# A change to a kernel

A Trainium2 kernel in raw Bass. Each change is traced through the code before it is run; then its result is given, and at the end why.

## The inputs

The reference program's inputs, by name, type and shape:

~~~text
x: float32 [8, 128, 256]
ctx_2048: float32 [8, 128, 256]
L0_attn_W_in: float32 [768, 256]
L0_attn_b_in: float32 [768]
L0_attn_W_out: float32 [256, 256]
L0_attn_b_out: float32 [256]
L0_xattn_W_fc: float32 [256, 256]
L0_xattn_b_fc: float32 [256]
L0_xattn_W_q: float32 [256, 256]
L0_xattn_b_q: float32 [256]
L0_xattn_W_k: float32 [256, 256]
L0_xattn_b_k: float32 [256]
L0_xattn_W_v: float32 [256, 256, 1, 1]
L0_xattn_b_v: float32 [256]
L0_ffn_gate_weight: float32 [64, 256]
L0_ffn_gate_up_weights: float32 [64, 256, 192]
L0_ffn_down_weights: float32 [64, 96, 256]
L1_attn_Wq: float32 [256, 256]
L1_attn_bq: float32 [256]
L1_attn_Wk: float32 [256, 256]
L1_attn_bk: float32 [256]
L1_attn_Wv: float32 [256, 256]
L1_attn_bv: float32 [256]
L1_attn_Wg: float32 [256, 256]
L1_attn_bg: float32 [256]
L1_attn_Wo: float32 [256, 256]
L1_attn_bo: float32 [256]
L1_xattn_Wq: float32 [512, 256]
L1_xattn_Wk: float32 [256, 64]
L1_xattn_Wv: float32 [256, 64]
L1_xattn_Wsk: float32 [256, 64]
L1_xattn_Wsv: float32 [256, 64]
L1_xattn_Wo: float32 [256, 256]
L1_ffn_router_weight: float32 [8, 256]
L1_ffn_gate_up_proj: float32 [8, 352, 256]
L1_ffn_down_proj: float32 [8, 256, 176]
L1_ffn_sh_gate_w: float32 [704, 256]
L1_ffn_sh_up_w: float32 [704, 256]
L1_ffn_sh_down_w: float32 [256, 704]
L1_ffn_shared_gate_w: float32 [1, 256]
~~~

## The kernel

This version passes the check below. Parts that the changes do not touch are left out, as marked.

~~~python
from contextlib import ExitStack
import numpy as np
import concourse.bass as bass
from concourse import mybir
F32 = mybir.dt.float32
F32R = mybir.dt.float32r
BF16 = mybir.dt.bfloat16
ALU = mybir.AluOpType
ACT = mybir.ActivationFunctionType
AX = mybir.AxisListType
P = 128
B = 8
T = B * P
D = 256
C = D // P
VW = 32
DH0, H0 = 16, 16
DH1, KV1, G1 = 8, 8, 4
HALF = 512
EPS = 1e-5
E0, I0, TOP0 = 64, 96, 8
E1, I1, TOP1 = 8, 176, 2
ISH = 704
UNITS_OF = {"C": E0 * I0, "F": E1 * I1 + ISH}
BLOCKS = {L: -(-n // P) for L, n in UNITS_OF.items()}
RUN = {"C": 32, "F": 16}
KR = 100
SENT = -3.0e38
def build(nc, a, out):
    ctx = ExitStack()
    with ctx:
        def sb(name, shape, dt=F32):
            return ctx.enter_context(nc.sbuf_tensor(name, shape, dt))
        sems = {}
        def S(name):
            if name not in sems:
                sems[name] = ctx.enter_context(nc.semaphore(name))
            return sems[name]
# ... lines 39 to 57 left out
        W = {}
        XT = const("A", "x_t")
        X = const("A", "x_rows")
# ... lines 61 to 64 left out
        CTXT = const("B", "ctx_t")
# ... lines 66 to 105 left out
        rr = e[1][:, 512:1024]
        rn = pT[0][:, 0:512]
        re = pT[0][:, 512:1024]
        f = [sb(f"f{u}", [P, 2 * D]) for u in range(2)]
        gx = refT[0][:, :, :].rearrange("p c q -> p (c q)")
        eg = [supT[u][:, :, :].rearrange("p c q -> p (c q)") for u in range(2)]
        qfT = qT[0]
# ... lines 113 to 132 left out
        XH, XL = (shared[0][:, k * C * T:(k + 1) * C * T].rearrange("p (c t) -> p c t", c=C) for k in range(2))
        WCOLS = C * 2 * P + D
        NW = 4
# ... lines 136 to 146 left out
        combine = {L: nc.dram_tensor(f"combine_{L}", [BLOCKS[L] * P // RUN[L], T], F32).ap() for L in "CF"}
        shared_row = nc.dram_tensor("shared_row", [1, T], F32).ap()
        ps = ctx.enter_context(nc.psum_tensor("ps", [P, 8, HALF], F32))
        SLOT = [ps[:, 2 * s:2 * s + 2, :] for s in range(2)]
        PT = [ps[:, 4 + s, :] for s in range(2)]
        OB = ps[:, 6, :]
        MB = ps[:, 7, :]
        Y = ps[:, 0:4, :]
        GU = [[ps[:, 4 + 2 * t + s, :] for s in range(2)] for t in range(2)]
# ... lines 156 to 162 left out
        ATTN = ("A", "B", "D", "E")
        UNITS = {"A": 2, "B": 2, "E": 8, "D": 0}
        ORDER = "ABCDEF"
        def nb(L, n):
            return ORDER.index(L) * B + n
# ... lines 168 to 171 left out
        BEFORE = {"B": "A", "C": "B", "D": "C", "E": "D", "F": "E"}
        NEXT_IS_MOE = ("B", "E")
        OTN = {"A": 1, "B": 1, "E": 2}
        def loaded(eng, layer):
            eng.wait_ge(S(f"{layer}_loaded"), 16 * len(loads[layer]))
        def settle(eng):
            eng.sem_inc(S("settled"), 1)
        def before_done(eng, L):
            if L in BEFORE:
                p = BEFORE[L]
                eng.wait_ge(S("xt"), nb(L, 1))
                eng.wait_ge(S("xrow"), nb(L, 2))
                if p in NEXT_IS_MOE:
                    eng.wait_ge(S(f"{p}_xl"), 1)
                    eng.wait_ge(S(f"{p}_cT"), 2 if p == "B" else 1)
        def two_layers(eng, part, L, M):
            def loop(turn):
                with eng.Fori(0, B // 2 - 1) as j:
                    turn(j * 2 + 2, 0, True, True, True)
                    turn(j * 2 + 3, 1, True, True, True)
            turn = part(eng, L)
            turn(0, 0, True, False, False)
            turn(1, 1, True, True, False)
            loop(turn)
            turn(B, 0, False, True, True)
            then = part(eng, M)
            then(0, 0, True, False, False)
            turn(B + 1, 1, False, False, True)
            then(1, 1, True, True, False)
            loop(then)
            then(B, 0, False, True, True)
            then(B + 1, 1, False, False, True)
        def first(i):
            return isinstance(i, int) and i == 0
        block = ctx.enter_context(nc.Block())
# ... lines 207 to 291 left out
        def pe_attention(pe, L):
            U = UNITS[L]
# ... lines 294 to 314 left out
            def project(i, s):
                pe.wait_ge(S(f"{L}_xs"), i + 1)
                if L == "B" or not first(i):
                    pe.wait_ge(S("sub"), nu(L, i * 2 + 1))
                sl = SLOT[(s + 1) % 2]
                if L == "A":
                    pe_T(pe, sl[:, 0, 0:D], W[L, "wq"], xs[s])
                    pe_T(pe, sl[:, 0, D:2 * D], W[L, "wk"], xs[s]).then_inc(S("A_qkps"), 1)
                if L == "B":
                    pe_T(pe, sl[:, 0, 0:D], W[L, "wfc"], xs[s])
                    pe_T(pe, sl[:, 0, D:2 * D], W[L, "wfc"], cs[s]).then_inc(S("B_fcps"), 1)
# ... lines 326 to 386 left out
            def transposes(b, n):
                g = b * U + n
                pe.wait_ge(S("exp"), nu(L, g + 1))
                for h, (free, done) in enumerate((("pca", "tra"), ("pcb", "trb"))):
                    pe.wait_ge(S(free), nu(L, g + 1))
                    for q in range(4):
                        at = (q * 2 + h) * P if L == "E" else (h * 4 + q) * P
                        mm = pe.transpose(PT[h][:, q * P:(q + 1) * P], e[n % 2][:, at:at + P], ident[:, :])
                    mm.then_inc(S(done), 1)
# ... lines 396 to 420 left out
            def out_rows(c, r):
                pe.wait_ge(S("ot"), {"A": 0, "B": B, "E": 2 * B}[L] + c * OTN[L] + r + 1)
                if r == 0:
                    pe.wait_ge(S("xt"), nb(L, c + 1))
                else:
                    pe.wait_ge(S(f"{L}_an"), c * 2 + 1)
                for k in range(4):
                    mm = pe.transpose(MB[:, k * P:(k + 1) * P], oT[:, r, k * P:(k + 1) * P], ident[:, :])
                mm.then_inc(S(f"{L}_otr"), 1)
            def out_T(c):
                if L == "D":
                    pe.wait_ge(S("xt"), nb(L, c + 1))
                pe.wait_ge(S(f"{L}_an"), (c + 1) * (2 if L == "E" else 1))
                for k in range(C):
                    mm = pe.transpose(MB[:, k * P:(k + 1) * P], an[:, k * P:(k + 1) * P], ident[:, :])
                mm.then_inc(S(f"{L}_atr"), 1)
            def out_project(c):
                pe.wait_ge(S(f"{L}_at"), c + 1)
                pe_rows(pe, MB[:, D:2 * D], W[L, "wo"], aT).then_inc(S("y"), 1)
            def ref_rows(c, s):
                pe.wait_ge(S("B_an"), c + 1)
                for k in range(C):
                    mm = pe.transpose(MB[:, D + k * P:D + (k + 1) * P], refT[s][:, k, :], ident[:, :])
                mm.then_inc(S("y"), 1)
            def x_T(c, s):
                pe.wait_ge(S("xn"), nb(L, c + 1))
                for k in range(C):
                    mm = pe.transpose(MB[:, k * P:(k + 1) * P], xn[s][:, k * P:(k + 1) * P], ident[:, :])
                mm.then_inc(S("xtr"), 1)
            def linear_project(i, s):
                pe.wait_ge(S("D_xs"), i + 1)
                if not first(i):
                    pe.wait_ge(S("D_qk"), i)
                    pe.wait_ge(S("D_gx"), i)
                    pe.wait_ge(S("D_v"), i)
                pe_rows(pe, ps[:, 0, :], W[L, "wqk"], xs[s]).then_inc(S("D_qkps"), 1)
                pe_rows(pe, ps[:, 1, 0:D], W[L, "wg"], xs[s]).then_inc(S("D_gps"), 1)
                pe_rows(pe, ps[:, 2, :], W[L, "wv"], xs[s]).then_inc(S("D_vps"), 1)
            def linear_sums(b, u):
                pe.wait_ge(S("D_f"), b + 1)
                for c in range(C):
                    mm = pe.transpose(ps[:, 3, c * P:(c + 1) * P], f[u][:, c * P:(c + 1) * P], ident[:, :])
                mm.then_inc(S("D_qfps"), 1)
                pe.wait_ge(S("D_v"), b + 1)
                for n, rows in enumerate((P // 2, P)):
                    for c in range(C):
                        mm = pe.matmul(ps[:, 4 + n, c * D:(c + 1) * D], f[u][0:rows, D + c * P:D + (c + 1) * P],
                                       v[u][0:rows, c * D:(c + 1) * D], start=True, stop=True)
                mm.then_inc(S("D_gmps"), 1)
            def linear_out(b):
                pe.wait_ge(S("D_qf"), b + 1)
                pe.wait_ge(S("D_gm"), b * 2 + 2)
                for n in range(2):
                    r = 64 * n
                    for c in range(C):
                        mm = pe.matmul(ps[r:r + 64, 6, c * D:(c + 1) * D], qfT[:, c, r:r + 64],
                                       gm[:, n, c * D:(c + 1) * D], start=True, stop=True,
                                       tile_position=(0, r))
                mm.then_inc(S("D_num"), 1)
            def turn_two(i, s, p, c, f):
                if c:
                    scores(i - 1, s, 0, p)
                if f:
                    out_rows(i - 2, 0)
                if c:
                    scores(i - 1, s, 1, p)
                if f and L == "B":
                    ref_rows(i - 2, s)
                if f and L == "A":
                    out_T(i - 2)
                if p:
                    project(i, s)
                if f and L == "A":
                    out_project(i - 2)
                if p and L == "A":
                    project2(i, s)
                if c:
                    transposes(i - 1, 0)
                if p and L == "B":
                    project2(i, s)
                if c:
                    transposes(i - 1, 1)
                    values(i - 1, s, 0)
                    values(i - 1, s, 1)
                if f:
                    x_T(i - 2, s)
            def turn_groups(i, s, p, c, f):
                for n in range(U):
                    if c:
                        scores(i - 1, s, n, p)
                    if n < 2 and f:
                        transposes(i - 2, n + U - 2)
                    if n >= 2 and c:
                        transposes(i - 1, n - 2)
                    if n == 5 and p:
                        queries(i, s, 1)
                        project2(i, s)
                    if n < 3 and f:
                        values(i - 2, 1 - s, n + U - 3)
                    if n >= 3 and c:
                        values(i - 1, s, n - 3)
                    if n == 4 and p:
                        queries(i, s, 0)
                    if f and n in (1, 3):
                        out_rows(i - 2, n // 2)
                    if f and n == 5:
                        out_T(i - 2)
                    if f and n == 6:
                        out_project(i - 2)
                    if f and n == 7:
                        x_T(i - 2, s)
            def turn_linear(i, s, p, c, f):
                if f:
                    out_T(i - 2)
                if c:
                    linear_sums(i - 1, 1 - s)
                if f:
                    out_project(i - 2)
                if c:
                    linear_out(i - 1)
                if p:
                    linear_project(i, s)
                if f:
                    x_T(i - 2, s)
            return {"A": turn_two, "B": turn_two, "D": turn_linear, "E": turn_groups}[L]
        def pe_router(pe, L):
            w = 16 if L == "E" else E0
            pe.wait_ge(S("xt"), nb(L, B + 1))
# ... lines 549 to 613 left out
                    mm.then_inc(S("xtr"), 1)
        @block.tensor
        def _(pe):
            two_layers(pe, pe_attention, "A", "B")
            pe_router(pe, "B")
            pe_moe(pe, "C")
            two_layers(pe, pe_attention, "D", "E")
            pe_router(pe, "E")
            pe_moe(pe, "F")
        def act_x(act, L, b, bank):
            act.wait_ge(S("xtr"), nb(L, b + 1))
            act.activation(XT[:, :, tok(b)], bank[:, 0:D].rearrange("p (c q) -> p c q", c=C), ACT.Copy)\
               .then_inc(S("xt"), 1)
        def act_attention(act, L):
            U = UNITS[L]
            scale = 0.25 if L != "E" else float(1.0 / np.sqrt(np.float32(DH1)))
            loaded(act, L)
            if L == "D":
                before_done(act, L)
            def relu(i, s):
                act.wait_ge(S("B_fcps"), i + 1)
                for n, dst in enumerate((refT, supT)):
                    for c in range(C):
                        at = n * D + c * P
                        act.activation(dst[s][:, c, :], SLOT[(s + 1) % 2][:, 0, at:at + P], ACT.Relu,
                                       bias=W[L, "bfc"][:, c:c + 1]).then_inc(S("B_fc"), 1)
            def queries(i, s):
                act.wait_ge(S(f"{L}_qkps"), i + 1)
                for c in range(C):
                    act.activation(qT[s][:, c, :], SLOT[(s + 1) % 2][:, 0 if L == "A" else 1, c * P:(c + 1) * P],
                                   ACT.Identity, bias=W[L, "bq"][:, c:c + 1]).then_inc(S(f"{L}_q"), 1)
            def high_queries(i, s):
                act.wait_ge(S("E_qps"), i + 1)
                if not first(i):
                    act.wait_ge(S("E_qm"), i * 2)
                act.activation(qh[:, :], SLOT[s][0:64, 0, :], ACT.Copy).then_inc(S("E_qh"), 1)
            def high_keys_and_values(i, s):
                act.wait_ge(S("E_vps"), i + 3)
                act.wait_ge(S("E_vone"), 2)
                act.activation(v[s][:, :].rearrange("p (h w) -> p h w", w=VW)[:, :, 0:DH1],
                               SLOT[s][:, 1, D:D + P].rearrange("p (h w) -> p h w", w=DH1), ACT.Copy)\
                   .then_inc(S("E_v"), 1)
                act.activation(kh[:, :], SLOT[s][0:64, 1, 0:2 * P], ACT.Copy).then_inc(S("E_kh"), 1)
            def masks(i, s):
                act.wait_ge(S(f"E_qst{s}"), i * 48 + 96 - 48 * s)
                for g in range(4):
                    ins = act.activation(qm[s][0:96, 4 + g].rearrange("p j q -> p (j q)"), qst[1][0:96, :].bitcast(F32),
                                         ACT.Copy, scale=gmask[:, g:g + 1])
                ins.then_inc(S("E_qma"), 1)
            def exps(b, n):
                act.wait_ge(S("sub"), nu(L, b * U + n + 3))
                act.activation(e[n % 2][:, :], e[n % 2][:, :], ACT.Exp, scale=scale).then_inc(S("exp"), 1)
            def copies(b, n):
                g = b * U + n
                act.wait_ge(S("pv"), nu(L, g + 1))
                for h, (ready, done) in enumerate((("tra", "pca"), ("trb", "pcb"))):
                    act.wait_ge(S(ready), nu(L, g + 1 + 2 * h))
                    act.activation(pT[n % 2][:, h * HALF:(h + 1) * HALF], PT[h], ACT.Copy).then_inc(S(done), 1)
            def outputs(b, r):
                act.wait_ge(S("pv"), nu(L, b * U + (r + 1) * U // OTN[L] + 2))
                act.activation(oT[:, r, :], OB, ACT.Copy).then_inc(S("ot"), 1)
            def out_T(c):
                act.wait_ge(S(f"{L}_atr"), c + 1)
                act.activation(aT[:, :, :].rearrange("p c q -> p (c q)"), MB[:, 0:D], ACT.Copy)\
                   .then_inc(S(f"{L}_at"), 1)
            def turn_two(i, s, p, c, f):
                if c:
                    exps(i - 1, 0)
                if f and L == "A":
                    out_T(i - 2)
                if c:
                    exps(i - 1, 1)
                if p and L == "B":
                    relu(i, s)
                if p and L == "A":
                    queries(i, s)
                if c:
                    copies(i - 1, 0)
                if p and L == "B":
                    queries(i, s)
                if c:
                    copies(i - 1, 1)
                    outputs(i - 1, 0)
                if f:
                    act_x(act, L, i - 2, MB)
            def turn_groups(i, s, p, c, f):
                for n in range(U):
                    if n == 7 and c:
                        outputs(i - 1, 0)
                    if n < 2 and f:
                        copies(i - 2, n + U - 2)
                    if n >= 2 and c:
                        copies(i - 1, n - 2)
                    if n == 2 and f:
                        outputs(i - 2, 1)
                    if n == 7 and p:
                        masks(i, s)
                    if c:
                        exps(i - 1, n)
                    if n == 5 and p:
                        high_queries(i, s)
                        high_keys_and_values(i, s)
                    if f and n == 5:
                        out_T(i - 2)
                    if f and n == 7:
                        act_x(act, L, i - 2, MB)
            def turn_linear(i, s, p, c, f):
                if f:
                    out_T(i - 2)
                if c:
                    act.wait_ge(S("D_qfps"), i)
                    act.activation(qfT[:, :, :].rearrange("p c q -> p (c q)"), ps[:, 3, 0:D], ACT.Copy)\
                       .then_inc(S("D_qf"), 1)
                if p:
                    act.wait_ge(S("D_gx"), i + 1)
                    act.activation(eg[s][:, :], gx[:, :], ACT.Exp, scale=-1.0).then_inc(S("D_eg"), 1)
                    act.wait_ge(S("D_rr"), i + 1)
                    act.activation(rn[:, :], rr[:, :], ACT.Relu, scale=-1.0).then_inc(S("D_rn"), 1)
                    act.wait_ge(S("D_rn"), i + 1)
                    act.activation(re[:, :], rn[:, :], ACT.Exp, scale=-1.0).then_inc(S("D_re"), 1)
                if f:
                    act_x(act, L, i - 2, MB)
            return {"A": turn_two, "B": turn_two, "D": turn_linear, "E": turn_groups}[L]
        def act_router(act, L):
            n_e = E0 if L == "B" else E1
            act.wait_ge(S("xt"), nb(L, B + 1))
            act.activation(XH[:, :, :], XT[:, :, :], ACT.Copy).then_inc(S(f"{L}_xh"), 1)
            act.wait_ge(S(f"{L}_lgm"), 1)
            act.activation(ex[:, 0:B * n_e], ex[:, 0:B * n_e], ACT.Exp).then_inc(S(f"{L}_ex"), 1)
            if L == "E":
                act.activation(sg[:, :], lg[:, 0:B * 16].rearrange("p (b n) -> p b n", n=16)[:, :, 15], ACT.Exp,
                               scale=-1.0).then_inc(S("E_sg"), 1)
            w = 16 if L == "E" else E0
            act.wait_ge(S(f"{L}_cps"), 2)
# ... lines 748 to 754 left out
        def act_moe(act, L):
            n = BLOCKS[L]
            before_done(act, L)
            def step(x, t):
# ... lines 759 to 763 left out
                if not first(x):
                    act.wait_ge(S(f"{L}_down"), x * 2 + t - 1)
                act.activation(ah[t][:, :], a2[t], ACT.Copy).then_inc(S("ah"), 1)
            for t in range(2):
                step(0, t)
# ... lines 769 to 781 left out
                           .then_inc(S("xt"), 2)
        @block.scalar
        def _(act):
            two_layers(act, act_attention, "A", "B")
            act_router(act, "B")
            act_moe(act, "C")
            two_layers(act, act_attention, "D", "E")
            act_router(act, "E")
            act_moe(act, "F")
        def dve_stats(dve, L, b, u):
# ... lines 792 to 795 left out
            dve.bn_aggr(agg[u][:, :], stats[:, :]).then_inc(S("agg"), 1)
        def dve_x(dve, L, b, u):
            dve.wait_ge(S("rstd"), nb(L, b + 1))
            dve.wait_ge(S("xrow"), nb(L, b + 1))
            dve.tensor_scalar(xn[u][:, :], z[u][:, :], agg[u][:, 0:1], rstd[u][:, :], ALU.subtract, ALU.mult)\
               .then_inc(S("xn"), 1)
        def dve_attention(dve, L):
            U = UNITS[L]
            loaded(dve, L)
            if L == "D":
                before_done(dve, L)
            def keys(i, s):
                dve.wait_ge(S(f"{L}_q"), i * 2 + 2)
                for c in range(C):
                    at = D + c * P
                    dve.scalar_tensor_tensor(kbd[s][:, c], bc(SLOT[(s + 1) % 2][:, 0 if L == "A" else 1, at:at + P], 1, 8),
                                             W[L, "bk"][:, c:c + 1], bc(hmask[:, :], 2, P), ALU.add, ALU.mult)\
                       .then_inc(S(f"{L}_kbd"), 1)
            def low_parts(i, s):
                for x, high, low, src in (("q", qh, ql, SLOT[s][0:64, 0, :]), ("k", kh, kl, SLOT[s][0:64, 1, 0:2 * P])):
                    dve.wait_ge(S(f"E_{x}h"), i + 1)
                    if x == "q" and not first(i):
                        dve.wait_ge(S("E_qma"), i)
                        dve.wait_ge(S("E_qm"), i * 2)
                    dve.tensor_tensor(low[:, :], src, high[:, :].bitcast(F32), ALU.subtract).then_inc(S(f"E_{x}l"), 1)
            def masks(i, s):
                dve.wait_ge(S(f"E_qst{s}"), i * 48 + 96 - 48 * s)
                for g in (0, 2):
                    dve.tensor_tensor(qm[s][0:96, g:g + 2].rearrange("p g j q -> p g (j q)"),
                                      bc(qst[0][0:96, :].bitcast(F32), 1, 2), bc(gmask[:, g:g + 2], 2, HALF),
                                      ALU.mult).then_inc(S("E_qm"), 1)
            def values(i, s):
                src = SLOT[(s + 1) % 2][:, 1 if L == "A" else 0, :]
                dve.wait_ge(S(f"{L}_vps"), i + 3)
                ones = W[L, "bv"] if L == "A" else W[L, "ones_v"]
                dve.tensor_tensor(v[s][:, :], src, ones[:, :], ALU.add).then_inc(S(f"{L}_v"), 1)
# ... lines 832 to 871 left out
            def linear_in(i, s):
# ... lines 873 to 888 left out
                dve.wait_ge(S("D_rb"), i * 2 + 2)
                dve.tensor_tensor(rr[:, :], ra[:, :], rb[:, :], ALU.add).then_inc(S("D_rr"), 1)
            def linear_features(i, s):
                dve.wait_ge(S("D_re"), i + 1)
                dve.scalar_tensor_tensor(f[s][:, :], rr[:, :], 0.0, re[:, :], ALU.max, ALU.add)\
                    .then_inc(S("D_f"), 1)
            def linear_masks(b):
                dve.wait_ge(S("D_gmps"), b + 1)
                for n in range(2):
                    dve.tensor_tensor(gm[:, n, :], ps[:, 4 + n, :], W[L, "blocks"][:, :], ALU.mult)\
                        .then_inc(S("D_gm"), 1)
            def linear_out(b, u):
                dve.wait_ge(S("D_num"), b + 1)
                num = ps[:, 6, :].rearrange("p (h w) -> p h w", w=VW)
                dve.tensor_scalar(den[:, :], num[:, :, DH0], 1e-6, None, ALU.add).then_inc(S("D_den"), 1)
                dve.wait_ge(S("D_den"), b + 1)
                dve.wait_ge(S("D_eg"), b + 1)
                dve.scalar_tensor_tensor(d2[:, :].rearrange("p (h w) -> p h w", w=DH0),
                                         eg[u][:, :].rearrange("p (h w) -> p h w", w=DH0), 1.0,
# ... lines 908 to 910 left out
                dve.wait_ge(S("D_r2"), b + 1)
                dve.tensor_tensor(an[:, :].rearrange("p (h w) -> p h w", w=DH0), num[:, :, 0:DH0],
                                  r2[:, :].rearrange("p (h w) -> p h w", w=DH0), ALU.mult).then_inc(S("D_an"), 1)
            def turn_two(i, s, p, c, f):
                if c:
                    unit(i - 1, s, 0)
                if f:
                    normalize(i - 2, 0)
                if c:
                    unit(i - 1, s, 1)
                if f:
                    residual(i - 2, s)
                if p:
                    keys(i, s)
                if f:
                    dve_x(dve, L, i - 2, s)
                if p:
                    values(i, s)
            def turn_groups(i, s, p, c, f):
                for n in range(U):
                    if c:
                        unit(i - 1, s, n)
                    if f and n in (1, 4):
                        normalize(i - 2, n // 3)
                    if p and n == 5:
                        low_parts(i, s)
                    if f and n == 6:
                        residual(i - 2, s)
                    if f and n == 7:
                        dve_x(dve, L, i - 2, s)
                    if p and n == 7:
                        masks(i, s)
            def turn_linear(i, s, p, c, f):
                if c:
                    linear_masks(i - 1)
                if f:
                    residual(i - 2, s)
                if c:
                    linear_out(i - 1, 1 - s)
                if p:
                    linear_in(i, s)
                if f:
                    dve_x(dve, L, i - 2, s)
                if p:
                    linear_features(i, s)
            if L == "E":
                for u in range(2):
                    dve.tensor_copy(v[u][:, :], W[L, "ones_v"][:, :]).then_inc(S("E_vone"), 1)
            return {"A": turn_two, "B": turn_two, "D": turn_linear, "E": turn_groups}[L]
        def dve_router(dve, L):
            n_e, k = (E0, TOP0) if L == "B" else (E1, TOP1)
            w = 16 if L == "E" else E0
# ... lines 963 to 966 left out
            done = [0]
            def then(ins):
                done[0] += 1
                ins.then_inc(rt, 1)
                dve.wait_ge(rt, done[0])
# ... lines 972 to 1044 left out
        @block.vector
        def _(dve):
            dve.memset(zero16[:, :], 0.0).then_inc(S("zero16"), 1)
            two_layers(dve, dve_attention, "A", "B")
            dve_router(dve, "B")
            dve_moe(dve, "C")
            two_layers(dve, dve_attention, "D", "E")
            dve_router(dve, "E")
            dve_moe(dve, "F")
        def newton(pool, L, b, n, var, tmp, y):
            st = S("newton")
            v_, p_, t0, t1, t2 = (tmp[:, k] for k in range(5))
            def then(ins, k):
                ins.then_inc(st, n)
                pool.wait_ge(st, nb(L, b) * 5 + n * k)
                if not isinstance(b, int):
                    settle(pool)
# ... lines 1062 to 1066 left out
            pool.tensor_tensor(y, t2, p_, ALU.mult).then_inc(S("rstd"), n)
        def pool_rstd(pool, L, b, u):
            pool.wait_ge(S("agg"), nb(L, b + 1))
            settle(pool)
            newton(pool, L, b, 1, agg[u][:, 1:2], newton8[:, :, 0:1], rstd[u][:, :])
        def pool_keep(pool, L, b, u):
            pool.wait_ge(S("xn"), nb(L, b + 1))
            settle(pool)
            pool.tensor_copy(X[:, bass.ds(b, 1), :].rearrange("p b d -> p (b d)"), xn[u][:, :])\
                .then_inc(S("xrow"), 1)
        def pool_attention(pool, L):
# ... lines 1078 to 1088 left out
            def stage(i, s):
                pool.wait_ge(S(f"{L}_vps"), i + 1)
                settle(pool)
                if L in ("B", "E"):
                    pool.wait_ge(S("xt"), nb(BEFORE[L], i + 2))
                    settle(pool)
                if L in ("B", "E"):
                    pool.tensor_copy(cs[s][:, :, :], CTXT[:, :, tok(i)])
                pool.tensor_copy(xs[s][:, :, :], XT[:, :, tok(i)]).then_inc(S(f"{L}_xs"), 1)
            def residual(c):
                pool.wait_ge(S("z"), nb(L, c + 1))
                settle(pool)
                if L in ("B", "E"):
                    pool.wait_ge(S("xrow"), nb(BEFORE[L], c + 3))
                    settle(pool)
                row = X[:, bass.ds(c, 1), :].rearrange("p b d -> p (b d)")
                bias = {"A": "bo", "B": "bv", "D": "bo"}.get(L)
                if bias:
                    pool.tensor_tensor(xb[:, :], row, W[L, bias][:, :], ALU.add).then_inc(S("xb"), 1)
                else:
                    pool.tensor_copy(xb[:, :], row).then_inc(S("xb"), 1)
            def rotary(i):
                pool.wait_ge(S("D_qk"), i + 1)
                pool.tensor_tensor(ra[:, :], qk[:, :], W[L, "cos"][:, :], ALU.mult).then_inc(S("D_ra"), 1)
            def spread_keys(i, s):
                pool.wait_ge(S("E_kl"), i + 1)
                settle(pool)
                for t in range(2):
                    for n, part in enumerate((kh, kh, kl)):
                        pool.dma_start(kT[s][t][32 * n:32 * n + 32].rearrange("p s k -> p (s k)"),
                                       part[32 * t:32 * t + 32]).then_inc(S(f"E_kst{s}"), 16)
            def turn(i, s, p, c, f):
                if p:
                    stage(i, s)
                if f:
                    residual(i - 2)
                if p and L == "E":
                    spread_keys(i, s)
                if f and L == "D":
                    pool_rstd(pool, L, i - 2, s)
                if p and L == "D":
                    rotary(i)
                if f and L == "D":
                    pool_keep(pool, L, i - 2, s)
                if f and L != "D":
                    pool_rstd(pool, L, i - 2, s)
                    pool_keep(pool, L, i - 2, s)
            return turn
        def pool_moe(pool, L):
            n = BLOCKS[L]
            if L == "F":
                pool.wait_ge(S("sps"), nu("E", B * UNITS["E"]))
                settle(pool)
            def split(x, u, k, j):
# ... lines 1143 to 1167 left out
        def _(pool):
            pool.memset(minus_half[:, :], -0.5).then_inc(S("half"), 1)
            pool.wait_ge(S("half"), 1)
            two_layers(pool, pool_attention, "A", "B")
            pool_moe(pool, "C")
            two_layers(pool, pool_attention, "D", "E")
            pool_moe(pool, "F")
def constants():
    def bf16(x):
# ... lines 1177 to 1181 left out
    c["causal_bf16"] = bf16(np.tile(np.where(k > q, big, np.float32(0)), (1, 4)))
# ... lines 1183 to 1196 left out
    c["D_cos"] = np.tile(np.repeat(cos, 2, 1), (1, 2 * H0))
    c["D_sin_lo"] = np.tile(-sin, (1, 2 * H0))
    c["D_sin_hi"] = np.tile(sin, (1, 2 * H0))
# ... lines 1200 to 1216 left out
def kernel(**inputs):
# ... lines 1218 to 1222 left out
    def T_layout(x):
        return chunks(x.reshape(T, D).T)
# ... lines 1225 to 1280 left out
    for name, x in d.items():
        arrays[f"in_{name}"] = np.ascontiguousarray(x)
        args[name] = nc.dram_tensor(f"in_{name}", x.shape, mybir.dt.from_np(x.dtype), kind="ExternalInput").ap()
    out = nc.dram_tensor("out", (B, P, D), F32, kind="ExternalOutput").ap()
# ... lines 1285 to 1288 left out
~~~

## The check

Each version is built for the chip and then run in the instruction-level simulator with its race detector on. The run must end, and the outputs must be finite and agree with the reference within bounds. A version can fail by a data race, a semaphore race, a deadlock, NaN or inf, wrong values, a read of memory that it has not written, or a refusal by the build. The simulator fills memory that was never written with NaN and refuses most reads of bytes that still belong to an earlier tile.

## Change 1, to the kernel above

~~~diff
--- before.py
+++ after.py
@@ -1,4 +1,5 @@
 from contextlib import ExitStack
+from types import SimpleNamespace
 import numpy as np
 import concourse.bass as bass
 from concourse import mybir
@@ -184,23 +185,23 @@
                 if p in NEXT_IS_MOE:
                     eng.wait_ge(S(f"{p}_xl"), 1)
                     eng.wait_ge(S(f"{p}_cT"), 2 if p == "B" else 1)
-        def two_layers(eng, part, L, M):
-            def loop(turn):
+        def two_layers(eng, part, turn_L, turn_M, L, M):
+            def turn(fn, x, i, s, *have):
+                fn(s, *((x, i - k) if h else None for k, h in enumerate(have)))
+            def loop(fn, x):
                 with eng.Fori(0, B // 2 - 1) as j:
-                    turn(j * 2 + 2, 0, True, True, True)
-                    turn(j * 2 + 3, 1, True, True, True)
-            turn = part(eng, L)
-            turn(0, 0, True, False, False)
-            turn(1, 1, True, True, False)
-            loop(turn)
-            turn(B, 0, False, True, True)
-            then = part(eng, M)
-            then(0, 0, True, False, False)
-            turn(B + 1, 1, False, False, True)
-            then(1, 1, True, True, False)
-            loop(then)
-            then(B, 0, False, True, True)
-            then(B + 1, 1, False, False, True)
+                    turn(fn, x, j * 2 + 2, 0, True, True, True)
+                    turn(fn, x, j * 2 + 3, 1, True, True, True)
+            x = part(eng, L)
+            turn(turn_L, x, 0, 0, True, False, False)
+            turn(turn_L, x, 1, 1, True, True, False)
+            loop(turn_L, x)
+            y = part(eng, M)
+            turn_L(0, (y, 0), (x, B - 1), (x, B - 2))
+            turn_M(1, (y, 1), (y, 0), (x, B - 1))
+            loop(turn_M, y)
+            turn(turn_M, y, B, 0, False, True, True)
+            turn(turn_M, y, B + 1, 1, False, False, True)
         def first(i):
             return isinstance(i, int) and i == 0
         block = ctx.enter_context(nc.Block())
@@ -477,72 +478,85 @@
                                        gm[:, n, c * D:(c + 1) * D], start=True, stop=True,
                                        tile_position=(0, r))
                 mm.then_inc(S("D_num"), 1)
-            def turn_two(i, s, p, c, f):
+            return SimpleNamespace(L=L, project=project, project2=project2, scores=scores,
+                                   transposes=transposes, values=values, out_rows=out_rows, out_T=out_T,
+                                   out_project=out_project, ref_rows=ref_rows, x_T=x_T,
+                                   linear_project=linear_project, linear_sums=linear_sums,
+                                   linear_out=linear_out, queries=queries)
+        def pe_two(s, p, c, f):
+            (P_, pb), (C_, cb), (F_, fb) = (x or (None, None) for x in (p, c, f))
+            if c:
+                C_.scores(cb, s, 0, bool(p))
+            if f:
+                F_.out_rows(fb, 0)
+            if c:
+                C_.scores(cb, s, 1, bool(p))
+            if f and F_.L == "B":
+                F_.ref_rows(fb, s)
+            if f and F_.L == "A":
+                F_.out_T(fb)
+            if p:
+                P_.project(pb, s)
+            if f and F_.L == "A":
+                F_.out_project(fb)
+            if p and P_.L == "A":
+                P_.project2(pb, s)
+            if c:
+                C_.transposes(cb, 0)
+            if p and P_.L == "B":
+                P_.project2(pb, s)
+            if c:
+                C_.transposes(cb, 1)
+                C_.values(cb, s, 0)
+                C_.values(cb, s, 1)
+            if f:
+                F_.x_T(fb, s)
+        def pe_groups(s, p, c, f):
+            (P_, pb), (C_, cb), (F_, fb) = (x or (None, None) for x in (p, c, f))
+            before = f and F_.L == "E"
+            U = UNITS["E"]
+            for n in range(U):
                 if c:
-                    scores(i - 1, s, 0, p)
-                if f:
-                    out_rows(i - 2, 0)
-                if c:
-                    scores(i - 1, s, 1, p)
-                if f and L == "B":
-                    ref_rows(i - 2, s)
-                if f and L == "A":
-                    out_T(i - 2)
-                if p:
-                    project(i, s)
-                if f and L == "A":
-                    out_project(i - 2)
-                if p and L == "A":
-                    project2(i, s)
-                if c:
-                    transposes(i - 1, 0)
-                if p and L == "B":
-                    project2(i, s)
-                if c:
-                    transposes(i - 1, 1)
-                    values(i - 1, s, 0)
-                    values(i - 1, s, 1)
-                if f:
-                    x_T(i - 2, s)
-            def turn_groups(i, s, p, c, f):
-                for n in range(U):
-                    if c:
-                        scores(i - 1, s, n, p)
-                    if n < 2 and f:
-                        transposes(i - 2, n + U - 2)
-                    if n >= 2 and c:
-                        transposes(i - 1, n - 2)
-                    if n == 5 and p:
-                        queries(i, s, 1)
-                        project2(i, s)
-                    if n < 3 and f:
-                        values(i - 2, 1 - s, n + U - 3)
-                    if n >= 3 and c:
-                        values(i - 1, s, n - 3)
-                    if n == 4 and p:
-                        queries(i, s, 0)
-                    if f and n in (1, 3):
-                        out_rows(i - 2, n // 2)
-                    if f and n == 5:
-                        out_T(i - 2)
-                    if f and n == 6:
-                        out_project(i - 2)
-                    if f and n == 7:
-                        x_T(i - 2, s)
-            def turn_linear(i, s, p, c, f):
-                if f:
-                    out_T(i - 2)
-                if c:
-                    linear_sums(i - 1, 1 - s)
-                if f:
-                    out_project(i - 2)
-                if c:
-                    linear_out(i - 1)
-                if p:
-                    linear_project(i, s)
-                if f:
-                    x_T(i - 2, s)
-            return {"A": turn_two, "B": turn_two, "D": turn_linear, "E": turn_groups}[L]
+                    C_.scores(cb, s, n, bool(p))
+                if n < 2 and before:
+                    F_.transposes(fb, n + U - 2)
+                if n >= 2 and c:
+                    C_.transposes(cb, n - 2)
+                if n == 5 and p:
+                    P_.queries(pb, s, 1)
+                    P_.project2(pb, s)
+                if n < 3 and before:
+                    F_.values(fb, 1 - s, n + U - 3)
+                if n >= 3 and c:
+                    C_.values(cb, s, n - 3)
+                if n == 4 and p:
+                    P_.queries(pb, s, 0)
+                if before and n in (1, 3):
+                    F_.out_rows(fb, n // 2)
+                if f and n == 5:
+                    F_.out_T(fb)
+                if f and n == 6:
+                    F_.out_project(fb)
+                if f and n == 7:
+                    F_.x_T(fb, s)
+        def pe_linear(s, p, c, f):
+            (P_, pb), (C_, cb), (F_, fb) = (x or (None, None) for x in (p, c, f))
+            if f:
+                F_.out_T(fb)
+            if c:
+                C_.linear_sums(cb, 1 - s)
+            if f:
+                F_.out_project(fb)
+            if c:
+                C_.linear_out(cb)
+            if p and P_.L == "D":
+                P_.linear_project(pb, s)
+            if p and P_.L == "E":
+                P_.queries(pb, s, 0)
+                P_.queries(pb, s, 1)
+                P_.project2(pb, s)
+            if f:
+                F_.x_T(fb, s)
         def pe_router(pe, L):
             w = 16 if L == "E" else E0
             pe.wait_ge(S("xt"), nb(L, B + 1))
@@ -614,10 +628,10 @@
                     mm.then_inc(S("xtr"), 1)
         @block.tensor
         def _(pe):
-            two_layers(pe, pe_attention, "A", "B")
+            two_layers(pe, pe_attention, pe_two, pe_two, "A", "B")
             pe_router(pe, "B")
             pe_moe(pe, "C")
-            two_layers(pe, pe_attention, "D", "E")
+            two_layers(pe, pe_attention, pe_linear, pe_groups, "D", "E")
             pe_router(pe, "E")
             pe_moe(pe, "F")
         def act_x(act, L, b, bank):
@@ -676,64 +690,80 @@
                 act.wait_ge(S(f"{L}_atr"), c + 1)
                 act.activation(aT[:, :, :].rearrange("p c q -> p (c q)"), MB[:, 0:D], ACT.Copy)\
                    .then_inc(S(f"{L}_at"), 1)
-            def turn_two(i, s, p, c, f):
+            def query_features(b):
+                act.wait_ge(S("D_qfps"), b + 1)
+                act.activation(qfT[:, :, :].rearrange("p c q -> p (c q)"), ps[:, 3, 0:D], ACT.Copy)\
+                   .then_inc(S("D_qf"), 1)
+            def exponentials(i, s):
+                act.wait_ge(S("D_gx"), i + 1)
+                act.activation(eg[s][:, :], gx[:, :], ACT.Exp, scale=-1.0).then_inc(S("D_eg"), 1)
+                act.wait_ge(S("D_rr"), i + 1)
+                act.activation(rn[:, :], rr[:, :], ACT.Relu, scale=-1.0).then_inc(S("D_rn"), 1)
+                act.wait_ge(S("D_rn"), i + 1)
+                act.activation(re[:, :], rn[:, :], ACT.Exp, scale=-1.0).then_inc(S("D_re"), 1)
+            return SimpleNamespace(L=L, relu=relu, queries=queries, high_queries=high_queries,
+                                   high_keys_and_values=high_keys_and_values, masks=masks, exps=exps,
+                                   copies=copies, outputs=outputs, out_T=out_T, query_features=query_features,
+                                   exponentials=exponentials)
+        def act_two(s, p, c, f):
+            (P_, pb), (C_, cb), (F_, fb) = (x or (None, None) for x in (p, c, f))
+            if c:
+                C_.exps(cb, 0)
+            if f and F_.L == "A":
+                F_.out_T(fb)
+            if c:
+                C_.exps(cb, 1)
+            if p and P_.L == "B":
+                P_.relu(pb, s)
+            if p and P_.L == "A":
+                P_.queries(pb, s)
+            if c:
+                C_.copies(cb, 0)
+            if p and P_.L == "B":
+                P_.queries(pb, s)
+            if c:
+                C_.copies(cb, 1)
+                C_.outputs(cb, 0)
+            if f:
+                act_x(nc.scalar, F_.L, fb, MB)
+        def act_groups(s, p, c, f):
+            (P_, pb), (C_, cb), (F_, fb) = (x or (None, None) for x in (p, c, f))
+            before = f and F_.L == "E"
+            U = UNITS["E"]
+            for n in range(U):
+                if n == 7 and c:
+                    C_.outputs(cb, 0)
+                if n < 2 and before:
+                    F_.copies(fb, n + U - 2)
+                if n >= 2 and c:
+                    C_.copies(cb, n - 2)
+                if n == 2 and before:
+                    F_.outputs(fb, 1)
+                if n == 7 and p:
+                    P_.masks(pb, s)
                 if c:
-                    exps(i - 1, 0)
-                if f and L == "A":
-                    out_T(i - 2)
-                if c:
-                    exps(i - 1, 1)
-                if p and L == "B":
-                    relu(i, s)
-                if p and L == "A":
-                    queries(i, s)
-                if c:
-                    copies(i - 1, 0)
-                if p and L == "B":
-                    queries(i, s)
-                if c:
-                    copies(i - 1, 1)
-                    outputs(i - 1, 0)
-                if f:
-                    act_x(act, L, i - 2, MB)
-            def turn_groups(i, s, p, c, f):
-                for n in range(U):
-                    if n == 7 and c:
-                        outputs(i - 1, 0)
-                    if n < 2 and f:
-                        copies(i - 2, n + U - 2)
-                    if n >= 2 and c:
-                        copies(i - 1, n - 2)
-                    if n == 2 and f:
-                        outputs(i - 2, 1)
-                    if n == 7 and p:
-                        masks(i, s)
-                    if c:
-                        exps(i - 1, n)
-                    if n == 5 and p:
-                        high_queries(i, s)
-                        high_keys_and_values(i, s)
-                    if f and n == 5:
-                        out_T(i - 2)
-                    if f and n == 7:
-                        act_x(act, L, i - 2, MB)
-            def turn_linear(i, s, p, c, f):
-                if f:
-                    out_T(i - 2)
-                if c:
-                    act.wait_ge(S("D_qfps"), i)
-                    act.activation(qfT[:, :, :].rearrange("p c q -> p (c q)"), ps[:, 3, 0:D], ACT.Copy)\
-                       .then_inc(S("D_qf"), 1)
-                if p:
-                    act.wait_ge(S("D_gx"), i + 1)
-                    act.activation(eg[s][:, :], gx[:, :], ACT.Exp, scale=-1.0).then_inc(S("D_eg"), 1)
-                    act.wait_ge(S("D_rr"), i + 1)
-                    act.activation(rn[:, :], rr[:, :], ACT.Relu, scale=-1.0).then_inc(S("D_rn"), 1)
-                    act.wait_ge(S("D_rn"), i + 1)
-                    act.activation(re[:, :], rn[:, :], ACT.Exp, scale=-1.0).then_inc(S("D_re"), 1)
-                if f:
-                    act_x(act, L, i - 2, MB)
-            return {"A": turn_two, "B": turn_two, "D": turn_linear, "E": turn_groups}[L]
+                    C_.exps(cb, n)
+                if n == 5 and p:
+                    P_.high_queries(pb, s)
+                    P_.high_keys_and_values(pb, s)
+                if f and n == 5:
+                    F_.out_T(fb)
+                if f and n == 7:
+                    act_x(nc.scalar, F_.L, fb, MB)
+        def act_linear(s, p, c, f):
+            (P_, pb), (C_, cb), (F_, fb) = (x or (None, None) for x in (p, c, f))
+            if f:
+                F_.out_T(fb)
+            if c:
+                C_.query_features(cb)
+            if p and P_.L == "D":
+                P_.exponentials(pb, s)
+            if p and P_.L == "E":
+                P_.high_queries(pb, s)
+                P_.high_keys_and_values(pb, s)
+                P_.masks(pb, s)
+            if f:
+                act_x(nc.scalar, F_.L, fb, MB)
         def act_router(act, L):
             n_e = E0 if L == "B" else E1
             act.wait_ge(S("xt"), nb(L, B + 1))
@@ -782,10 +812,10 @@
                            .then_inc(S("xt"), 2)
         @block.scalar
         def _(act):
-            two_layers(act, act_attention, "A", "B")
+            two_layers(act, act_attention, act_two, act_two, "A", "B")
             act_router(act, "B")
             act_moe(act, "C")
-            two_layers(act, act_attention, "D", "E")
+            two_layers(act, act_attention, act_linear, act_groups, "D", "E")
             act_router(act, "E")
             act_moe(act, "F")
         def dve_stats(dve, L, b, u):
@@ -911,52 +941,61 @@
                 dve.wait_ge(S("D_r2"), b + 1)
                 dve.tensor_tensor(an[:, :].rearrange("p (h w) -> p h w", w=DH0), num[:, :, 0:DH0],
                                   r2[:, :].rearrange("p (h w) -> p h w", w=DH0), ALU.mult).then_inc(S("D_an"), 1)
-            def turn_two(i, s, p, c, f):
-                if c:
-                    unit(i - 1, s, 0)
-                if f:
-                    normalize(i - 2, 0)
-                if c:
-                    unit(i - 1, s, 1)
-                if f:
-                    residual(i - 2, s)
-                if p:
-                    keys(i, s)
-                if f:
-                    dve_x(dve, L, i - 2, s)
-                if p:
-                    values(i, s)
-            def turn_groups(i, s, p, c, f):
-                for n in range(U):
-                    if c:
-                        unit(i - 1, s, n)
-                    if f and n in (1, 4):
-                        normalize(i - 2, n // 3)
-                    if p and n == 5:
-                        low_parts(i, s)
-                    if f and n == 6:
-                        residual(i - 2, s)
-                    if f and n == 7:
-                        dve_x(dve, L, i - 2, s)
-                    if p and n == 7:
-                        masks(i, s)
-            def turn_linear(i, s, p, c, f):
-                if c:
-                    linear_masks(i - 1)
-                if f:
-                    residual(i - 2, s)
-                if c:
-                    linear_out(i - 1, 1 - s)
-                if p:
-                    linear_in(i, s)
-                if f:
-                    dve_x(dve, L, i - 2, s)
-                if p:
-                    linear_features(i, s)
             if L == "E":
                 for u in range(2):
                     dve.tensor_copy(v[u][:, :], W[L, "ones_v"][:, :]).then_inc(S("E_vone"), 1)
-            return {"A": turn_two, "B": turn_two, "D": turn_linear, "E": turn_groups}[L]
+            return SimpleNamespace(L=L, keys=keys, low_parts=low_parts, masks=masks, values=values, unit=unit,
+                                   normalize=normalize, residual=residual, linear_in=linear_in,
+                                   linear_features=linear_features, linear_masks=linear_masks,
+                                   linear_out=linear_out)
+        def dve_two(s, p, c, f):
+            (P_, pb), (C_, cb), (F_, fb) = (x or (None, None) for x in (p, c, f))
+            if c:
+                C_.unit(cb, s, 0)
+            if f:
+                F_.normalize(fb, 0)
+            if c:
+                C_.unit(cb, s, 1)
+            if f:
+                F_.residual(fb, s)
+            if p:
+                P_.keys(pb, s)
+            if f:
+                dve_x(nc.vector, F_.L, fb, s)
+            if p:
+                P_.values(pb, s)
+        def dve_groups(s, p, c, f):
+            (P_, pb), (C_, cb), (F_, fb) = (x or (None, None) for x in (p, c, f))
+            for n in range(UNITS["E"]):
+                if c:
+                    C_.unit(cb, s, n)
+                if f and F_.L == "E" and n in (1, 4):
+                    F_.normalize(fb, n // 3)
+                if p and n == 5:
+                    P_.low_parts(pb, s)
+                if f and n == 6:
+                    F_.residual(fb, s)
+                if f and n == 7:
+                    dve_x(nc.vector, F_.L, fb, s)
+                if p and n == 7:
+                    P_.masks(pb, s)
+        def dve_linear(s, p, c, f):
+            (P_, pb), (C_, cb), (F_, fb) = (x or (None, None) for x in (p, c, f))
+            if c:
+                C_.linear_masks(cb)
+            if f:
+                F_.residual(fb, s)
+            if c:
+                C_.linear_out(cb, 1 - s)
+            if p and P_.L == "D":
+                P_.linear_in(pb, s)
+            if f:
+                dve_x(nc.vector, F_.L, fb, s)
+            if p and P_.L == "D":
+                P_.linear_features(pb, s)
+            if p and P_.L == "E":
+                P_.low_parts(pb, s)
+                P_.masks(pb, s)
         def dve_router(dve, L):
             n_e, k = (E0, TOP0) if L == "B" else (E1, TOP1)
             w = 16 if L == "E" else E0
@@ -1045,10 +1084,10 @@
         @block.vector
         def _(dve):
             dve.memset(zero16[:, :], 0.0).then_inc(S("zero16"), 1)
-            two_layers(dve, dve_attention, "A", "B")
+            two_layers(dve, dve_attention, dve_two, dve_two, "A", "B")
             dve_router(dve, "B")
             dve_moe(dve, "C")
-            two_layers(dve, dve_attention, "D", "E")
+            two_layers(dve, dve_attention, dve_linear, dve_groups, "D", "E")
             dve_router(dve, "E")
             dve_moe(dve, "F")
         def newton(pool, L, b, n, var, tmp, y):
@@ -1117,23 +1156,24 @@
                     for n, part in enumerate((kh, kh, kl)):
                         pool.dma_start(kT[s][t][32 * n:32 * n + 32].rearrange("p s k -> p (s k)"),
                                        part[32 * t:32 * t + 32]).then_inc(S(f"E_kst{s}"), 16)
-            def turn(i, s, p, c, f):
-                if p:
-                    stage(i, s)
-                if f:
-                    residual(i - 2)
-                if p and L == "E":
-                    spread_keys(i, s)
-                if f and L == "D":
-                    pool_rstd(pool, L, i - 2, s)
-                if p and L == "D":
-                    rotary(i)
-                if f and L == "D":
-                    pool_keep(pool, L, i - 2, s)
-                if f and L != "D":
-                    pool_rstd(pool, L, i - 2, s)
-                    pool_keep(pool, L, i - 2, s)
-            return turn
+            return SimpleNamespace(L=L, stage=stage, residual=residual, rotary=rotary, spread_keys=spread_keys)
+        def pool_turn(s, p, c, f):
+            (P_, pb), (F_, fb) = (x or (None, None) for x in (p, f))
+            if p:
+                P_.stage(pb, s)
+            if f:
+                F_.residual(fb)
+            if p and P_.L == "E":
+                P_.spread_keys(pb, s)
+            if f and F_.L == "D":
+                pool_rstd(nc.gpsimd, F_.L, fb, s)
+            if p and P_.L == "D":
+                P_.rotary(pb)
+            if f and F_.L == "D":
+                pool_keep(nc.gpsimd, F_.L, fb, s)
+            if f and F_.L != "D":
+                pool_rstd(nc.gpsimd, F_.L, fb, s)
+                pool_keep(nc.gpsimd, F_.L, fb, s)
         def pool_moe(pool, L):
             n = BLOCKS[L]
             if L == "F":
@@ -1168,9 +1208,9 @@
         def _(pool):
             pool.memset(minus_half[:, :], -0.5).then_inc(S("half"), 1)
             pool.wait_ge(S("half"), 1)
-            two_layers(pool, pool_attention, "A", "B")
+            two_layers(pool, pool_attention, pool_turn, pool_turn, "A", "B")
             pool_moe(pool, "C")
-            two_layers(pool, pool_attention, "D", "E")
+            two_layers(pool, pool_attention, pool_turn, pool_turn, "D", "E")
             pool_moe(pool, "F")
 def constants():
     def bf16(x):
~~~

### Trace

1. Hunks in order.
- Import of `SimpleNamespace`.
- `two_layers`: takes `turn_L, turn_M`. `turn(B)` of L, `then(0)`, `turn(B + 1)` and `then(1)` become two merged turns. `part(eng, M)` moves ahead of L's turn B.
- PE: turns become `pe_two`, `pe_groups`, `pe_linear`. They touch banks 0-7, `v`, `f`, `qfT`, `D_*` and `E_*`.
- PE calls in `block.tensor`.
- ACT: `query_features`, `exponentials`, `act_two`, `act_groups`, `act_linear`. The E preparation joins the linear turn.
- ACT calls.
- DVE: `dve_two`, `dve_groups`, `dve_linear`. The `ones_v` copies stay inside `dve_attention`.
- DVE calls.
- Pool: `pool_turn`, covering `E_kl`, `rstd`, `xrow` and the staging DMAs.
- Pool calls.

2. Python plumbing. `turn(fn, x, i, s, *have)` calls `fn(s, p, c, f)` with pairs `(x, i)`, `(x, i-1)`, `(x, i-2)`. At i=0 with flags True, False, False this gives `((x,0), None, None)`. In the loop, j=0 gives i=2 and 3, and the last trip, j=2, gives i=6 and 7. The loop range is `B // 2 - 1` = 3 trips, as before. The generator `(x or (None, None) for x in ...)` unpacks three pairs (two in `pool_turn`). The names put in the namespaces were all called by the old turns in the same function. Plumbing closes.

3. Steady turns. For a single layer the bodies of `pe_two`, `act_two`, `dve_two` and `pool_turn` list the same calls as before with `i`, `i-1`, `i-2` substituted. `act.wait_ge(S("D_qfps"), i)` became `b + 1` with b = i-1, the same number. Only the handover differs.

4. Handover A to B: `turn_L(0, (B,0), (A,7), (A,6))`. PE `project(0, 0)` for B waits `B_xs` 1 and `sub` nu("B",1). Pool `stage(0, 0)` comes first in `pool_turn`. It waits `xt` nb("A",2), which is A's second block and was finished in the loop, and `B_vps` 1, whose starting credits are in lines left out. DVE runs `unit(A7)` for n=0, `normalize(A6)`, `unit(A7)` for n=1, `residual(A6)`, `keys(B0)`, `dve_x(A6)`, `values(B0)`. Pool does `residual(A6)` and then, since the layer is not E, goes straight to `pool_rstd`. No printed cycle appears here. What `scores`, `unit` and `nu` wait on is left out.

5. Handover D to E: does anything emitted by `part(eng, "E")` at build time suffer from being moved? In `dve_attention`, `loaded(dve, L)` comes first, and at the end
`if L == "E": for u in range(2): dve.tensor_copy(v[u][:, :], W[L, "ones_v"][:, :]).then_inc(S("E_vone"), 1)`.
These copies write all of `v[0]` and `v[1]`. Before the change they were issued after D's `turn(B, 0, False, True, True)`. That turn starts with `linear_masks(7)`, waiting `D_gmps` ≥ 8, the increment on PE's last matmul of `linear_sums(7)`. Thus PE had finished with `v` by then. After the change they are issued straight after the loop, ahead of that wait.

6. Who still reads `v` then? Last loop trip: DVE runs `linear_in(7, 1)` (partly left out) and ends with `linear_features(7, 1)`, which raises `D_f` to 8. PE's turn 7 in the loop did `linear_sums(6, 0)` and `linear_project(7, 1)`. PE's merged turn is `pe_linear(0, (E,0), (D,7), (D,6))`, where `C_.linear_sums(cb, 1 - s)` is `linear_sums(7, 1)`. It waits `D_f` 8 and `D_v` 8, then runs the matmuls with moving operand `v[u][0:rows, c * D:(c + 1) * D]`, u=1. So `v[1]` is live until `D_gmps` reaches 8.

7. Is there an order between that read and DVE's copy into `v[1]`? After raising `D_f` to 8, DVE meets only `loaded(dve, "E")`, which waits `E_loaded` for weight DMAs. PE waits `D_f` and `D_v`, both raised before the copies. `E_vone` is waited on only by ACT. The engines run independently and only semaphores order them, as the Trainium skill's architecture overview states. So the copy and the read are unordered. They also come at about the same moment: `D_f` reaching 8 releases PE into two transposes and then the matmuls, while DVE goes on to copy `v[0]` and then `v[1]`. When the copy wins, the last D block multiplies by E's `ones_v`. `v[0]` is safe: DVE's turn 7 ran `linear_masks(6)`, which waited `D_gmps` 7.

8. Could `E_loaded` supply the order by accident? What releases E's loads is left out. To order the copy it would have to depend on PE's `linear_sums(7)`. PE also calls `part(pe, "E")` before that turn; whether it waits on `E_loaded` is left out, so nothing printed gives this edge.

9. Remaining places: the Pool and DVE order in the same turn. `pool_turn(0, (E,0), (D,7), (D,6))` runs `stage(0)`, `residual(6)` of D, then `spread_keys(0, 0)`, which waits `E_kl` ≥ 1, and only then `pool_rstd` for D6, which raises `rstd` to nb("D",7). `dve_linear(0, ...)` runs `linear_masks(7)`, `residual(6)`, `linear_out(7, 1)`, `dve_x(6)` waiting `rstd` ≥ nb("D",7), and only then `low_parts(0, 0)`, which raises `E_kl`.

10. Is this a true cycle? DVE sits in `dve_x(D6)` until Pool runs `pool_rstd(D6)`; Pool sits in `spread_keys` until DVE runs `low_parts(E0)`. nb("D",7) = 3*8+7 = 31, and the 31st `rstd` count comes only from `newton` in that `pool_rstd`. Each queue issues in program order. In `dve_groups` the order is `low_parts` at n=5 and `dve_x` at n=7, which is why E's steady turns do not lock. The handover does lock, on every schedule.

11. PSUM in the same handover. E's `queries(0)` write the SLOT banks; their waits are left out. Bank 3 is read by ACT for `qfT`, and PE's `linear_out` waits `D_qf` 8 before going on. Banks 4 and 5 are covered by its wait on `D_gm` 16. Bank 6 is next written by E's `values`, which need `exp`, which needs DVE's `unit` issued after D's `linear_out(7)`. No further fault shows.

12. Weighing. Two faults stand. The DVE copy into `v[1]` against PE's matmul read of D block 7 is unordered by any printed line, and both accesses are executed before the queues lock, since neither needs `E_kl` nor `rstd` 31. The cycle between `spread_keys` and `dve_x` is certain but is met later, after PE has read `v[1]` and DVE has gone through `linear_out(7)`. With the race detector on, the forecast is that the data race on `v[1]` is reported first; were it missed, the run would end in the deadlock.

Verdict before the run: it fails with a data race (chance of passing: 2 in 100).

### Result

The version failed with a data race.

~~~text
RaceCondition: Single-core race (core 0)
READ(v1) without proper synchronization with prior op WRITE(v1) which is DVE instruction #681, but this READ is only synchronized with DVE instructions through #679.
Prior Instruction I-4479 : DVE TensorCopy out=[dt.float32@v1_set:[[512, 128], [1, 512]]] in=[dt.float32@arena_set+8192:[[9856, 128], [1, 512]]]  update:S[E_vone]++1
Current Instruction I-1548 :  PE Matmult wait:S[D_v]>=8 out=[dt.float32@ps_set+2048:[[4096, 128], [1, 256]]] in=[dt.float32@v1_set:[[512, 64], [1, 256]], dt.float32@f1_set+256:[[512, 64], [1, 128]]] start_tensor_calc=True stop_tensor_calc=True tile_size=(64, 128) tile_position=(0, 0) 
~~~

## Trying a fix

Step 7 found this: DVE #681, I-4479, is the copy into `v[1]`, and PE's I-1548 is block 7's matmul after `D_v` 8. DVE needs `D_gmps` 8 before both copies. Pool's order is mended too, for the cycle of steps 9 and 10.

~~~diff
--- before.py
+++ after.py
@@ -943,4 +943,5 @@
                                   r2[:, :].rearrange("p (h w) -> p h w", w=DH0), ALU.mult).then_inc(S("D_an"), 1)
             if L == "E":
+                dve.wait_ge(S("D_gmps"), B)
                 for u in range(2):
                     dve.tensor_copy(v[u][:, :], W[L, "ones_v"][:, :]).then_inc(S("E_vone"), 1)
@@ -1164,8 +1165,8 @@
             if f:
                 F_.residual(fb)
+            if f and F_.L == "D":
+                pool_rstd(nc.gpsimd, F_.L, fb, s)
             if p and P_.L == "E":
                 P_.spread_keys(pb, s)
-            if f and F_.L == "D":
-                pool_rstd(nc.gpsimd, F_.L, fb, s)
             if p and P_.L == "D":
                 P_.rotary(pb)
~~~

`D_gmps` 8 follows the last read of `v[1]`, and PE needs nothing from the waiting DVE to raise it. Pool now raises `rstd` 31 before it waits for `E_kl`, so `dve_x` and `low_parts` can follow; in the next turn `low_parts` precedes `residual(7)`, so no cycle returns. No count changes. The risk is a buffer or bank shared between D's `linear_out(7)` and E's earlier preparation on ACT and PE, whose waits are partly left out. Chance of passing: 66 in 100.

The patched version passed the check.

The run confirms that the two hunks together pass, not on a chip; neither was run alone, so the cycle of steps 9 and 10 was never shown by a run. The wait cures the race: PE's last read of `v[1]` now precedes the copy. It also holds the copy into `v[0]`, which step 7 found safe, so that overlap with PE is given up. The forecast's doubt about shared buffers rested on left-out waits.

## Why change 1 failed

The deciding rule is from the Trainium skill's architecture overview: engines run in parallel and synchronize only through semaphores. Before the change the copies stood behind `linear_masks(7)` in DVE's queue, and its wait protected `v[1]`.

For the second fault the rule is that each queue issues in order, so two queues lock when each waits for a count that the other raises further on. Before the change `pool_rstd` for D's block 6 came in D's turn, ahead of E's `spread_keys`.

On a chip the copy could overwrite D's last block of values with E's ones pattern, so harm is possible there; not run.

The trace in hindsight. The forecast was right; steps 5 to 7 decided it, with the exact pair.

Step 2 is false: "were all called by the old turns"; `query_features` and `exponentials` are new names for code that stood inline in `turn_linear`.

Step 4 is false: "`xt` nb("A",2), which is A's second block". `out_rows(0, 0)` waits `xt` 1 before any `act_x` can run, so one credit exists, and 2 means A's first block.

Steps 4, 8 and 11 leaned on left-out lines. The result settles step 8's doubt: `E_loaded` gave no order.

The second fault, `spread_keys` waiting `E_kl` against `dve_x` waiting `rstd` 31, was not run on its own. The patched version does not have it: `pool_rstd` now precedes `spread_keys`.

To carry over. When a setup call is moved ahead of an old layer's last turn, list the instructions it issues at once, and for each buffer they touch check that a wait, direct or through other engines, still orders them after the earlier accesses that they conflict with. When the turns of two layers are merged, check also that no two queues each wait for a count that the other raises only further on.
